# A change to a kernel

A Trainium2 kernel in raw Bass. Each change is traced through the code before it is run; then its result is given, and at the end why.

## The inputs

From the reference program:

~~~python
kernel_name = 'mk_xattn_ffn_d1_seqx_r4_1186a9'
~~~

The reference program's inputs, by name, type and shape:

~~~text
x: float32 [8, 256, 256]
ctx_1024: float32 [8, 77, 256]
mask_BxSxS2_ik1: int32 [8, 256, 77]
L0_xattn_gamma: float32 [256]
L0_xattn_beta: float32 [256]
L0_ffn_w_gate: float32 [256, 8]
L0_ffn_w_gate_up: float32 [8, 256, 2048]
L0_ffn_w_down: float32 [8, 1024, 256]
~~~

## The kernel

This version passes the check below. Parts that the changes do not touch are left out, as marked.

~~~python
from contextlib import ExitStack
import concourse.bass as bass
from concourse import mybir
F32 = mybir.dt.float32
F32R = mybir.dt.float32r
BF16 = mybir.dt.bfloat16
F16 = mybir.dt.float16
I32 = mybir.dt.int32
ALU = mybir.AluOpType
ACT = mybir.ActivationFunctionType
X = mybir.AxisListType.X
P = 128
OFF = -1e36
LOWEST = -3e38
# ... lines 15 to 18 left out
def build(nc, x, ctx, mask, gamma, beta, w_gate, w_gate_up, w_down, out):
    B, S, D = x.shape
    T = ctx.shape[1]
    E, _, F2 = w_gate_up.shape
    F = F2 // 2
    KD = D // P
    TOK = B * S
    NT = TOK // P
    TPB = S // P
    NBLK = block_count(TOK, E)
    HALF = F // 2
    CH = HALF // P
    TE = T + E
    PIECE = 4 * D
    PIECES = (KD * F2 + F // P * D) // PIECE
# ... lines 34 to 40 stand in the diff
    REGION = FULL * P
    VAL = D + 1 + E
# ... lines 43 to 49 stand in the diff
    ctx_t = ctx.rearrange("b t d -> t b d")
    out_t = out[0:TOK, :].rearrange("(b p j) d -> p b j d", b=B, j=TPB)
    rows_d = nc.dram_tensor("rows_d", (TOK + 1 + P, ROW), F32).ap()
    rows_t = rows_d[1:TOK + 1, :].rearrange("(b p j) d -> p b (j d)", b=B, j=TPB)
    with ExitStack() as stack:
        def sb(name, shape, dt=F32):
            return stack.enter_context(nc.sbuf_tensor(name, shape, dt))
        def sem(name):
            return stack.enter_context(nc.semaphore(name))
        ident = sb("ident", [P, P])
        before = sb("before", [P, P], BF16)
        ones = sb("ones", [P, P], BF16)
        ones_f = sb("ones_f", [P, P])
# ... lines 63 to 69 stand in the diff
        empty = sb("empty", [P, ROW])
# ... lines 71 to 73 left out
        gamma_b = sb("gamma_b", [P, ROW])
        beta_b = sb("beta_b", [P, D])
# ... lines 76 to 78 left out
        wg_sb = sb("wg_sb", [P, KD, 3, E])
        x_sb = sb("x_sb", [P, NT, ROW])
        cap = sb("cap", [P, NT, T])
        vals = sb("vals", [T, B, VAL])
        ctx_sum = sb("ctx_sum", [T, B])
# ... lines 84 to 89 stand in the diff
        gated = sb("gated", [P, 2, HALF])
        y_sb = sb("y_sb", [P, 2, D])
        scaled = sb("scaled", [P, 2, TPB, ROW])
        xT = gated[:, :, :].rearrange("p s (j c) -> p s j c", j=TPB * KD)
# ... lines 94 to 97 left out
        rstd = sb("rstd", [P, NT])
# ... lines 99 to 102 left out
        versus = sb("versus", [P, NT // 2, E, E])
        beaten = sb("beaten", [P, NT // 2, E, E])
# ... lines 105 to 115 stand in the diff
        cum_part = sb("cum_part", [P, E, E])
# ... lines 117 to 142 left out
        share_at = sb("share_at", [P, 2])
# ... lines 144 to 146 left out
        tokT_lo = sb("tokT_lo", [P, 2, KD, P], F32R)
# ... lines 148 to 160 stand in the diff
        ps_pT = [bank[i][0:T, 256:512].rearrange("p (j c) -> p j c", j=TPB) for i in (2, 3)]
        ps_att = [bank[i][:, 0:VAL] for i in (4, 5, 6)]
        ps_ctxT = bank[7][:, 0:2 * KD * T].rearrange("p (b k t) -> p b k t", b=2, k=KD)
# ... lines 164 to 168 left out
        ps_token = bank[5][:, 0:P]
# ... lines 170 to 173 left out
        ps_y = bank[7]
# ... lines 175 to 178 left out
        def tiles(b):
            return slice(TPB * b, TPB * (b + 1))
        def span(g):
            return slice(g[0], g[-1] + 1)
        x_in = [sem(f"x_in{b}") for b in range(B)]
        ctx_in = [sem(f"ctx_in{i}") for i in range(2)]
        mask_in = [sem(f"mask_in{i}") for i in range(2)]
        gamma_in = sem("gamma_in")
        beta_in = sem("beta_in")
# ... lines 188 to 191 left out
        zeroed = sem("zeroed")
        const = sem("const")
        begin_set = sem("begin_set")
# ... lines 195 to 205 left out
        ctx_sum_set = sem("ctx_sum_set")
        ctx_mean_set = sem("ctx_mean_set")
        vals_set = sem("vals_set")
        ctxT_ps = sem("ctxT_ps")
# ... lines 210 to 221 stand in the diff
        masked = sem("masked")
        x_gate_set = sem("x_gate_set")
        probs_set = sem("probs_set")
        pT_ps = sem("pT_ps")
# ... lines 226 to 235 left out
        route = sem("route")
        chosen_set = sem("chosen_set")
# ... lines 238 to 244 stand in the diff
        warm_i_set = sem("warm_i_set")
# ... lines 246 to 256 left out
        other_set = sem("other_set")
# ... lines 258 to 266 stand in the diff
        row_var_set = sem("row_var_set")
# ... lines 268 to 278 left out
        down_done = sem("down_done")
        y_low_set = sem("y_low_set")
        y_set = sem("y_set")
        added = sem("added")
        def arrival(b, s):
            return 8 * (b - s) + 16
        def later(b, n):
            return not isinstance(b, int) or b >= n
        def split_high(eng, c):
            eng.wait_ge(raw_in, 16 * (c + 1))
            eng.activation(w2[:, bass.ds(c % (2 * PIECES), 1), :, 0, :].rearrange("p a g d -> p (a g) d"),
                           raw[:, bass.ds(c % RAW, 1)].rearrange("p a g d -> p (a g) d"), ACT.Copy).then_inc(w_hi, 1)
        def split_low(eng, c):
            eng.wait_ge(w_hi, c + 1)
            piece = w2[:, bass.ds(c % (2 * PIECES), 1)]
            eng.tensor_tensor(piece[:, :, :, 1, :].rearrange("p a g d -> p (a g) d"),
                              raw[:, bass.ds(c % RAW, 1)].rearrange("p a g d -> p (a g) d"),
                              piece[:, :, :, 0, :].rearrange("p a g d -> p (a g) d").bitcast(F32),
                              ALU.subtract).then_inc(w_lo, 1)
# ... lines 298 to 360 left out
        @block.gpsimd
# ... lines 362 to 395 stand in the diff
            pool.affine_select(out=up_to[:], in_=up_to[:], compare_op=ALU.is_ge, fill=0.0, base=0,
# ... lines 397 to 412 stand in the diff
            pool.iota(warm_i[:], pattern=[[0, 1]], base=0, channel_multiplier=1).then_inc(warm_i_set, 1)
            pool.iota(block_start[:], pattern=[[P, NBLK]], base=0, channel_multiplier=0,
# ... lines 415 to 441 stand in the diff
                    pool.wait_ge(lead_set, b - 1)
# ... lines 443 to 448 stand in the diff
                pool.tensor_tensor(row_rstd[:, s:s + 1], row_var[:, s:s + 1], neg_half[:, 0:1], ALU.pow).then_inc(row_rstd_set, 1)
            def add(b):
                pool.wait_ge(y_set, b + 1)
# ... lines 452 to 461 left out
            pool.wait_ge(rows_out, 16 * B)
            pool.wait_ge(gather_0_set, 1)
            gather(0, gather_0[:, 0:1])
# ... lines 465 to 472 stand in the diff
            pool.wait_ge(x1_out, 16 * B)
            pool.wait_ge(spare_out, 16)
# ... lines 475 to 480 stand in the diff
            add(NBLK - 1)
            pool.wait_ge(added, 16 * NBLK)
        @block.vector
        def _(dve):
            done = {route: 0, tables: 0, index: 0}
            def after(chain):
                dve.wait_ge(chain, done[chain])
# ... lines 488 to 498 stand in the diff
                    if t % TPB == 0:
                        dve.wait_ge(x_in[t // TPB], 16)
                    dve.bn_stats(stats[:, t, :], x_sb[:, t, 0:D]).then_inc(stats1, 1)
                for t in range(4 * i, 4 * (i + 1)):
                    dve.wait_ge(stats1, t + 1)
                    dve.bn_aggr(mv[:, t, :], stats[:, t, :]).then_inc(mv1, 1)
                dve.wait_ge(mv1, 4 * (i + 1))
# ... lines 506 to 523 stand in the diff
                dve.wait_ge(att_ps, TPB * (b + 1))
                dve.wait_ge(x_gate_set, b + 1)
                for t in range(TPB * b, TPB * (b + 1)):
                    dve.scalar_tensor_tensor(out=z[:, t, :], in0=ps_att[t % 3][:, D + 1:VAL], scalar=att_scale[:, t:t + 1],
                                             in1=x_gate[:, t, :], op0=ALU.mult, op1=ALU.add).then_inc(z_last, 1)
            def scaled_values(b, j):
                t = TPB * b + j
                dve.wait_ge(gamma_in, 16)
                dve.wait_ge(att_scale_set, b + 1)
                dve.wait_ge(att_ps, t + 1)
                if b >= 2:
                    dve.wait_ge(x1_set, b - 1)
                dve.scalar_tensor_tensor(out=scaled[:, b % 2, j, :], in0=ps_att[t % 3][:, 1:VAL], scalar=att_scale[:, t:t + 1],
                                         in1=gamma_b[:], op0=ALU.mult, op1=ALU.mult).then_inc(scaled_set, 1)
            def choose(g):
# ... lines 539 to 552 left out
                dve.tensor_scalar(chosen[:, part, :], losses[:, part, :], 1.5, None, ALU.is_lt).then_inc(chosen_set, 1)
            def slots(i, g):
                n, part = len(g), span(g)
                dve.wait_ge(chosen_set, i + 1)
# ... lines 557 to 589 stand in the diff
                if not isinstance(b, int):
                    dve.sem_inc(row_seen, 1)
                dve.bn_aggr(row_mv[:, s, :], row_stat[:, s, :]).then_inc(row_mv_set, 1)
                dve.wait_ge(top_set, b + 1)
                dve.tensor_scalar(other[:, s:s + 1], own, top[:, s, 0:1], top[:, s, 1:2], ALU.subtract, ALU.subtract).then_inc(other_set, 1)
# ... lines 595 to 602 left out
            def block_experts():
                after(tables)
                start_row = block_start[:].unsqueeze(2).to_broadcast([1, NBLK, E - 1])
                step(tables, dve.tensor_tensor(past[:], start_row, ends_row, ALU.is_ge))
                after(tables)
# ... lines 608 to 649 stand in the diff
            scaled_values(B - 1, 0)
            scaled_values(B - 1, 1)
# ... lines 652 to 663 stand in the diff
            dve.wait_ge(token_ps, len(GROUPS))
            step(index, dve.tensor_scalar(spare_0[:], ps_token[:, 0:1], 0.0, spare_no[:], ALU.is_equal, ALU.mult))
            after(index)
            dve.tensor_tensor(gather_0[:], ps_token[:, 0:1], spare_0[:], ALU.add).then_inc(gather_0_set, 1)
# ... lines 668 to 672 left out
            step(tables, dve.tensor_reduce(ends[:], cum_part[:], X, ALU.add))
            after(tables)
# ... lines 675 to 684 stand in the diff
                                  ALU.subtract).then_inc(tokT_lo_set, 1)
            def gate_half(b, s, h):
# ... lines 687 to 689 left out
                dve.scalar_tensor_tensor(out=act[:, h, :], in0=ps_u[h][:, :], scalar=row_rstd[:, s:s + 1], in1=gated[:, h, :],
                                         op0=ALU.mult, op1=ALU.mult).then_inc(act_set, 1)
            def act_low(b, h):
                dve.wait_ge(aT_hi_set, 2 * b + h + 1)
# ... lines 694 to 699 stand in the diff
                dve.scalar_tensor_tensor(out=y_sb[:, s, :], in0=ps_y[:, 0:D], scalar=share_at[:, s:s + 1],
                                         in1=y_low[:], op0=ALU.mult, op1=ALU.add).then_inc(y_set, 1)
            def expert_of(b):
                return dve.value_load(expert_t[0:1, bass.ds(b, 1)], min_val=0, max_val=E - 1)
            def experts(b, s, last=False, ahead=True):
# ... lines 705 to 714 left out
# ... lines 715 to 720 stand in the diff
            after(index)
            dve.tensor_tensor(gather_i[:], at_blocks, spare_at[:], ALU.add).then_inc(gather_set, 1)
# ... lines 723 to 765 left out
# ... lines 766 to 778 stand in the diff
            def copy_xT(b):
                act_e.wait_ge(xT_ps, b + 1)
                if b >= 2:
# ... lines 782 to 792 stand in the diff
                    act_e.wait_ge(att_ps, TPB * (b - 1))
                act_e.activation(probsT[:, b % 2], ps_pT[b % 2], ACT.Copy).then_inc(pT_set, 1)
            def square(t):
                act_e.wait_ge(att_ps, t + 1)
                if t >= 2:
# ... lines 798 to 844 stand in the diff
            act_e.wait_ge(gather_0_set, 1)
            act_e.activation(packed[:, 0:FULL], ps_token[:, 0:FULL], ACT.Copy).then_inc(packed_set, 1)
# ... lines 847 to 865 left out
            def weigh(b, s):
                act_e.wait_ge(lead_set, b + 1)
                if later(b, 2):
                    act_e.wait_ge(y_set, b - 1)
# ... lines 870 to 881 stand in the diff
                weigh(b, s)
                if not last:
                    tok_high(b + 1, 1 - s)
# ... lines 885 to 891 stand in the diff
# ... lines 892 to 905 left out
# ... lines 906 to 912 stand in the diff
                for _ in range(n):
                    pe.matmul(to[:, :].rearrange("p (a c) -> p a c", a=4), ones[:], ones[:].unsqueeze(1).to_broadcast([P, 4, P]),
                              start=True, stop=True)
            def turn_ctx(g):
                pe.wait_ge(vals_set, 2 * (g + 1))
                if g > 0:
                    pe.wait_ge(ctxg_set, g)
                    spin(1, bank[7])
                for b in range(2):
                    for k in range(KD):
                        ins = pe.transpose(ps_ctxT[:, b, k, :], vals[:, 2 * g + b, 1 + k * P:1 + (k + 1) * P], ident[0:T, 0:T])
                ins.then_inc(ctxT_ps, 1)
            def gate_ctx(g):
                pe.wait_ge(ctxT_set, g + 1)
                pe.wait_ge(wg_set, 2)
                for b in range(2):
                    for k in range(KD):
                        ins = pe.matmul(ps_ctxg[:, b, :], ctxT[:, 2 * g + b, k, 0:T], wg_sb[:, k, 1, :], start=(k == 0), stop=(k == KD - 1))
                ins.then_inc(ctxg_ps, 1)
            def turn_x(b):
                pe.wait_ge(x_in[b], 16)
                if b >= 2:
                    pe.wait_ge(xT_set, b - 1)
                    spin(1, bank[b % 2])
                for j in range(TPB):
                    for k in range(KD):
                        ins = pe.transpose(ps_xT[b % 2][:, KD * j + k, :], x_sb[:, TPB * b + j, k * P:(k + 1) * P], ident[:])
                ins.then_inc(xT_ps, 1)
            def logits(b):
# ... lines 942 to 958 stand in the diff
            def values(b):
# ... lines 960 to 963 left out
                for j in range(TPB):
# ... lines 965 to 968 left out
                    spin(1, bank[4 + t % 3])
# ... lines 970 to 976 stand in the diff
                    pe.wait_ge(rank_read, i)
                pe.wait_ge(chosen_set, i + 1)
                for t in g:
                    pe.matmul(ps_rank[:, t, :], before[:], chosen[:, t, :], start=False, stop=True, skip_group_check=True)
                    ins = pe.matmul(ps_rank[:, t + 1:NT + 1, :], ones[:], chosen[:, t, :].unsqueeze(1).to_broadcast([P, NT - t, E]),
# ... lines 982 to 997 stand in the diff
                ins = pe.matmul(ps_colsum, ones_f[:], w_gate_sb[:, k, :], start=(k == 0), stop=(k == KD - 1))
            ins.then_inc(colsum_ps, 1)
# ... lines 1000 to 1002 left out
# ... lines 1003 to 1029 stand in the diff
            pe.wait_ge(scaled_set, NT)
            spin(3, bank[1])
            tokens(0, GROUPS[0])
            tokens(1, GROUPS[1])
# ... lines 1034 to 1043 stand in the diff
            spin(4, bank[1])
# ... lines 1045 to 1054 stand in the diff
                if later(b, 1):
                    pe.wait_ge(tokT_lo_set, b)
                for k in range(KD):
                    ins = pe.transpose(ps_tokT[:, k * P:(k + 1) * P], tok[:, s, k * P:(k + 1) * P], ident[:])
# ... lines 1059 to 1144 left out
    B, S, D = inputs["x"].shape
# ... lines 1146 to 1149 left out
~~~

## The check

Each version is built for the chip and then run in the instruction-level simulator with its race detector on. The run must end, and the outputs must be finite and agree with the reference within bounds. A version can fail by a data race, a semaphore race, a deadlock, NaN or inf, wrong values, a read of memory that it has not written, or a refusal by the build. The simulator fills memory that was never written with NaN and refuses most reads of bytes that still belong to an earlier tile.

## Change 1, to the kernel above

~~~diff
--- before.py
+++ after.py
@@ -34,7 +34,9 @@
     GU = KD * F2 // PIECE
     RAW = 3
     ROW = D + E
-    BY_ACT = NT - 5
+    BY_ACT = NT - 1
+    MASKED = -2.0 ** 119
+    ROUND = 1.5 * 2.0 ** 30
     QUOTA = 2
     PAIRS = B // 2
     FULL = TOK // P
@@ -43,7 +45,7 @@
     EPS_COL = 16.0 * EPS ** 0.5
     COLS = NBLK + FULL + 1
     GROUPS = [range(0, 4), range(4, 8), range(8, NT - 2), range(NT - 2, NT)]
-    assert NBLK % 2 == 1 and HALF == 512 and TPB == 2 and KD == 2 and F == PIECE and D == 2 * P and D == 16 ** 2
+    assert PIECES % RAW == 0 and NBLK % 2 == 1 and HALF == 512 and TPB == 2 and KD == 2 and F == PIECE and D == 2 * P and D == 16 ** 2
     assert E * FULL == P and TOK <= 2048 and NT == 16
     x_t = x.rearrange("b (p j) d -> p b j d", j=TPB)
     mask_t = mask.rearrange("b (p j) t -> p b (j t)", j=TPB)
@@ -63,7 +65,10 @@
         up_to = sb("up_to", [P, E, E])
         least = sb("least", [P, E, E])
         neg_half = sb("neg_half", [P, NT])
-        count_to = sb("count_to", [P, P], F16)
+        ident_b = sb("ident_b", [P, P], BF16)
+        neg_count = sb("neg_count", [P, P], F16)
+        count_hi = sb("count_hi", [P, P])
+        neg_number = sb("neg_number", [P, NT])
         number = sb("number", [P, NT])
         spare_no = sb("spare_no", [P, 1])
         begin = sb("begin", [P, (NT + 1) * E])
@@ -84,6 +89,7 @@
         ctx_mean = sb("ctx_mean", [T, B])
         ctxT = sb("ctxT", [P, B, KD, TE])
         probs = sb("probs", [P, 2, TPB, T])
+        most = sb("most", [P, NT])
         neg_max = sb("neg_max", [P, NT])
         tok = sb("tok", [P, 2, ROW])
         act = sb("act", [P, 2, HALF])
@@ -105,11 +111,10 @@
         losses = sb("losses", [P, NT, E])
         chosen = sb("chosen", [P, NT, E], BF16)
         slot_c = sb("slot_c", [P, NT, E])
-        last_slot = sb("last_slot", [P, NT])
         both = sb("both", [P, NT])
-        slot_i = sb("slot_i", [P, NT, 2], I32)
-        parts_i = sb("parts_i", [P, 2, NT, 2], I32)
-        parts = sb("parts", [P, 2, NT, 2])
+        slot = sb("slot", [P, NT, 2])
+        neg_lo = sb("neg_lo", [P, NT, 2])
+        hi = sb("hi", [P, NT, 2])
         count_up = sb("count_up", [P, E], I32)
         blocks_i = sb("blocks_i", [P, E], I32)
         padded = sb("padded", [P, E])
@@ -148,13 +153,18 @@
         aT_hi = sb("aT_hi", [P, 2, CH, P], F32R)
         aT_lo = sb("aT_lo", [P, 2, CH, P], F32R)
         y_low = sb("y_low", [P, D])
+        share_beta = sb("share_beta", [P, 2, D])
         silu_ready = sb("silu_ready", [P, 1])
         row_stat = sb("row_stat", [P, 2, 6])
         row_mv = sb("row_mv", [P, 2, 2])
         row_var = sb("row_var", [P, 2])
         row_rstd = sb("row_rstd", [P, 2])
-        place_sel = sb("place_sel", [P, 2 * NT, P], F16)
+        place_early = act[:, :, :].rearrange("p h f -> p (h f)").bitcast(F16).rearrange("p (n c) -> p n c", c=P)
+        place_late = sb("place_late", [P, NT, P], F16)
         token_sel = sb("token_sel", [P, 2 * NT, P], F16)
+        def place_sel(t):
+            return (place_early if t < NT // 2 else place_late)[:, 2 * t % NT:2 * t % NT + 2, :]
+        ban = sb("ban", [P, NT, T], BF16)
         bank = [stack.enter_context(nc.psum_tensor(f"bank{i}", [P, 512], F32)) for i in range(8)]
         ps_xT = [bank[i][:, :].rearrange("p (j c) -> p j c", j=TPB * KD) for i in (0, 1)]
         ps_logit = [bank[i][:, 0:TPB * TE].rearrange("p (j t) -> p j t", j=TPB) for i in (2, 3)]
@@ -210,12 +220,12 @@
         ctxT_set = sem("ctxT_set")
         ctxg_ps = sem("ctxg_ps")
         ctxg_set = sem("ctxg_set")
-        cap_set = sem("cap_set")
+        ban_set = sem("ban_set")
+        most_set = sem("most_set")
         stats1 = sem("stats1")
         mv1 = sem("mv1")
         var1 = sem("var1")
         rstd1 = sem("rstd1")
-        xb_set = sem("xb_set")
         xT_ps = sem("xT_ps")
         xT_set = sem("xT_set")
         logit_ps = sem("logit_ps")
@@ -238,7 +248,8 @@
         begin_ps = sem("begin_ps")
         rank_ps = sem("rank_ps")
         rank_read = sem("rank_read")
-        sel_set = sem("sel_set")
+        token_set = sem("token_set")
+        last_place = sem("last_place")
         parts_set = sem("parts_set")
         apart_set = sem("apart_set")
         place_set = sem("place_set")
@@ -258,9 +269,11 @@
         lead_set = sem("lead_set")
         odds_set = sem("odds_set")
         share_set = sem("share_set")
+        share_beta_set = sem("share_beta_set")
         w_hi = sem("w_hi")
         w_lo = sem("w_lo")
         tok_in = [sem(f"tok_in{i}") for i in range(2)]
+        tok_beta = sem("tok_beta")
         row_stats_set = sem("row_stats_set")
         row_mv_set = sem("row_mv_set")
         row_seen = sem("row_seen")
@@ -362,34 +375,28 @@
         def _(pool):
             pool.memset(ident[:], 0.0).then_inc(zeroed, 1)
             pool.memset(before[:], 0.0).then_inc(zeroed, 1)
+            pool.memset(ident_b[:], 0.0).then_inc(zeroed, 1)
             pool.memset(up_to[:], 1.0).then_inc(zeroed, 1)
             pool.memset(least[:], 0.0).then_inc(zeroed, 1)
             pool.memset(ones[:], 1.0).then_inc(const, 1)
             pool.memset(ones_f[:], 1.0).then_inc(const, 1)
             pool.memset(neg_half[:], -0.5).then_inc(const, 1)
-            pool.wait_ge(zeroed, 4)
+            pool.wait_ge(zeroed, 5)
             pool.affine_select(out=ident[:], in_=ident[:], compare_op=ALU.not_equal, fill=1.0, base=0,
                                pattern=[[-1, P]], channel_multiplier=1).then_inc(const, 1)
-            def caps(i):
-                pool.wait_ge(mask_in[min(i, 1)], 16)
-                part = cap[:, 4 * i:4 * (i + 1), :]
-                pool.tensor_scalar(part, part.bitcast(I32), 0.0, -OFF, ALU.is_equal, ALU.mult).then_inc(cap_set, 1)
             def x_rstd(i):
                 pool.wait_ge(var1, i + 1)
                 pool.tensor_tensor(rstd[:, 4 * i:4 * (i + 1)], var_eps[:, 4 * i:4 * (i + 1)], neg_half[:, 0:4],
                                    ALU.pow).then_inc(rstd1, 1)
-            def add_beta(b):
-                pool.wait_ge(xT_ps, b + 1)
-                pool.tensor_tensor(x_sb[:, tiles(b), 0:D], x_sb[:, tiles(b), 0:D], beta_b[:].unsqueeze(1).to_broadcast([P, TPB, D]),
-                                   ALU.add).then_inc(xb_set, 1)
             def scales(b):
                 pool.wait_ge(squared, TPB * (b + 1))
                 pool.tensor_tensor(att_scale[:, tiles(b)], att_var[:, tiles(b)], neg_half[:, 0:TPB], ALU.pow).then_inc(att_scale_set, 1)
             def x1(b):
                 pool.wait_ge(scaled_set, TPB * (b + 1))
-                pool.wait_ge(xb_set, b + 1)
                 pool.wait_ge(x_gate_set, b + 1)
                 pool.tensor_tensor(x_sb[:, tiles(b), :], scaled[:, b % 2], x_sb[:, tiles(b), :], ALU.add).then_inc(x1_set, 1)
+            pool.affine_select(out=ident_b[:], in_=ident_b[:], compare_op=ALU.not_equal, fill=1.0, base=0,
+                               pattern=[[-1, P]], channel_multiplier=1).then_inc(const, 1)
             pool.affine_select(out=before[:], in_=before[:], compare_op=ALU.is_ge, fill=1.0, base=0,
                                pattern=[[-1, P]], channel_multiplier=1).then_inc(const, 1)
             pool.memset(vals[:, :, 0:1], EPS_COL).then_inc(eps_col_set, 1)
@@ -397,16 +404,18 @@
                                pattern=[[1, E], [-1, E]], channel_multiplier=0).then_inc(const, 1)
             pool.affine_select(out=least[:], in_=least[:], compare_op=ALU.is_ge, fill=TINY, base=-1,
                                pattern=[[1, E], [-1, E]], channel_multiplier=0).then_inc(const, 1)
-            pool.iota(count_to[:], pattern=[[1, P]], base=0, channel_multiplier=0,
+            pool.iota(neg_count[:], pattern=[[-1, P]], base=0, channel_multiplier=0,
+                      allow_small_or_imprecise_dtypes=True).then_inc(const, 1)
+            pool.iota(count_hi[:], pattern=[[P, P]], base=int(ROUND), channel_multiplier=0,
                       allow_small_or_imprecise_dtypes=True).then_inc(const, 1)
             pool.memset(begin[:], 0.0).then_inc(begin_set, 1)
             pool.wait_ge(begin_set, 1)
             pool.iota(begin[:, 0:NT * E].rearrange("p (n e) -> p n e", e=E), pattern=[[0, NT], [REGION // P, E]], base=0,
                       channel_multiplier=0, allow_small_or_imprecise_dtypes=True).then_inc(begin_set, 1)
-            pool.wait_ge(begin_set, 2)
-            pool.tensor_scalar(begin[:, 0:NT * E], begin[:, 0:NT * E], 1.0 / P, None, ALU.add).then_inc(begin_set, 1)
             pool.iota(number[:].rearrange("p (b j) -> p b j", j=TPB), pattern=[[S, B], [1, TPB]], base=1, channel_multiplier=TPB,
                       allow_small_or_imprecise_dtypes=True).then_inc(const, 1)
+            pool.iota(neg_number[:].rearrange("p (b j) -> p b j", j=TPB), pattern=[[-S, B], [-1, TPB]], base=-1,
+                      channel_multiplier=-TPB, allow_small_or_imprecise_dtypes=True).then_inc(const, 1)
             pool.memset(gamma_b[:, D:ROW], 1.0).then_inc(const, 1)
             pool.iota(spare_no[:], pattern=[[0, 1]], base=TOK + 1, channel_multiplier=1,
                       allow_small_or_imprecise_dtypes=True).then_inc(const, 1)
@@ -415,27 +424,19 @@
                       allow_small_or_imprecise_dtypes=True).then_inc(const, 1)
             pool.memset(packed[:], 0.0).then_inc(packed_zero, 1)
             pool.memset(empty[:], 0.0).then_inc(empty_set, 1)
-            pool.wait_ge(const, 12)
+            pool.wait_ge(const, 15)
             pool.wait_ge(centred_set, 1)
             pool.tensor_copy(ctxT[:, :, :, T:TE], wg_sb[:, :, 0, :].unsqueeze(1).to_broadcast([P, B, KD, E])).then_inc(ctxw_set, 1)
-            caps(0)
             x_rstd(0)
-            caps(1)
             x_rstd(1)
-            pool.wait_ge(beta_in, 16)
-            add_beta(0)
             scales(0)
-            caps(2)
             x_rstd(2)
-            add_beta(1)
+            x1(0)
             scales(1)
-            x1(0)
-            caps(3)
             x_rstd(3)
             for b in range(2, B):
-                add_beta(b)
+                x1(b - 1)
                 scales(b)
-                x1(b - 1)
             def gather(b, at):
                 if b >= 2:
                     pool.wait_ge(tokT_ps, b - 1)
@@ -443,6 +444,10 @@
                 pool.indirect_dma_start(
                     out=tok[:, b % 2, :], out_offset=None,
                     in_=rows_d, in_offset=bass.IndirectOffsetOnAxis(ap=at, axis=0)).then_inc(tok_in[b % 2], 16)
+            def add_beta(b):
+                pool.wait_ge(beta_in, 16)
+                pool.wait_ge(tok_in[b % 2], arrival(b, b % 2))
+                pool.tensor_tensor(tok[:, b % 2, 0:D], tok[:, b % 2, 0:D], beta_b[:], ALU.add).then_inc(tok_beta, 1)
             def row_scale(b):
                 pool.wait_ge(row_var_set, b + 1)
                 s = b % 2
@@ -465,8 +470,11 @@
             row_scale(0)
             pool.wait_ge(gather_set, 1)
             gather(1, gather_i[:, 1:2])
+            pool.wait_ge(tok_beta, 1)
+            add_beta(1)
             row_scale(1)
             gather(2, gather_i[:, 2:3])
+            add_beta(2)
             row_scale(2)
             pool.wait_ge(warm_in, 16)
             pool.wait_ge(out_set, 1)
@@ -475,6 +483,7 @@
             for b in range(1, NBLK):
                 if b + 2 < NBLK:
                     gather(b + 2, gather_i[:, b + 2:b + 3])
+                    add_beta(b + 2)
                 add(b - 1)
                 if b + 2 < NBLK:
                     row_scale(b + 2)
@@ -488,11 +497,15 @@
             def step(chain, ins):
                 ins.then_inc(chain, 1)
                 done[chain] += 1
-            def ctx_means(b0, b1):
-                dve.wait_ge(ctx_in[0 if b0 == 0 else 1], 16)
+            def ctx_means(i, b0, b1):
+                dve.wait_ge(ctx_in[min(i, 1)], 16)
                 dve.tensor_reduce(ctx_sum[:, b0:b1], vals[:, b0:b1, 1:D + 1], X, ALU.add).then_inc(ctx_sum_set, 1)
-                dve.wait_ge(ctx_sum_set, 1 if b0 == 0 else 2)
+                dve.wait_ge(ctx_sum_set, i + 1)
                 dve.tensor_scalar(ctx_mean[:, b0:b1], ctx_sum[:, b0:b1], -1.0 / D, None, ALU.mult).then_inc(ctx_mean_set, 1)
+            def bans(i, b0, b1):
+                dve.wait_ge(mask_in[i], 16)
+                part = slice(TPB * b0, TPB * b1)
+                dve.tensor_scalar(ban[:, part, :], cap[:, part, :].bitcast(I32), 0.0, MASKED, ALU.is_equal, ALU.mult).then_inc(ban_set, 1)
             def x_stats(i):
                 four = slice(4 * i, 4 * (i + 1))
                 for t in range(4 * i, 4 * (i + 1)):
@@ -506,18 +519,14 @@
                 dve.tensor_scalar(var_eps[:, four], mv[:, four, 1], EPS, None, ALU.add).then_inc(var1, 1)
             def masked_logits(b):
                 dve.wait_ge(logit_ps, b + 1)
-                dve.wait_ge(cap_set, b // 2 + 1)
-                dve.wait_ge(rstd1, b // 2 + 1)
-                if b >= 2:
-                    dve.wait_ge(pT_ps, b - 1)
-                for j in range(TPB):
-                    t = TPB * b + j
-                    dve.tensor_tensor_reduce(out=probs[:, b % 2, j, :], in0=ps_logit[b % 2][:, j, 0:T], in1=cap[:, t, :],
-                                             scale=rstd[:, t:t + 1], scalar=-LOWEST, op0=ALU.add, op1=ALU.min,
-                                             accum_out=neg_max[:, t:t + 1]).then_inc(masked, 1)
+                dve.tensor_reduce(most[:, tiles(b)], ps_logit[b % 2][:, :, 0:T], X, ALU.max).then_inc(most_set, 1)
                 dve.wait_ge(bias_set, 1)
                 dve.tensor_tensor(x_gate[:, tiles(b), :], ps_logit[b % 2][:, :, T:TE], over_t(bias_g[:], TPB),
                                   ALU.add).then_inc(x_gate_set, 1)
+                dve.wait_ge(most_set, b + 1)
+                dve.wait_ge(rstd1, b // 2 + 1)
+                dve.scalar_tensor_tensor(out=neg_max[:, tiles(b)], in0=most[:, tiles(b)], scalar=-1.0, in1=rstd[:, tiles(b)],
+                                         op0=ALU.mult, op1=ALU.mult).then_inc(masked, 1)
             def last_gates():
                 b = B - 1
                 dve.wait_ge(att_scale_set, b + 1)
@@ -557,33 +566,34 @@
                 dve.wait_ge(rank_ps, i + 1)
                 dve.tensor_tensor(slot_c[:, part, :], ps_rank[:, part, :], chosen[:, part, :], ALU.mult).then_inc(rank_read, 1)
                 dve.wait_ge(rank_read, i + 1)
-                step(route, dve.tensor_reduce(last_slot[:, part], slot_c[:, part, :], X, ALU.max))
+                step(route, dve.tensor_reduce(slot[:, part, 1], slot_c[:, part, :], X, ALU.max))
                 step(route, dve.tensor_reduce(both[:, part], slot_c[:, part, :], X, ALU.add))
                 after(route)
-                step(route, dve.scalar_tensor_tensor(out=slot_i[:, part, 0], in0=both[:, part], scalar=-1.0, in1=last_slot[:, part],
-                                                     op0=ALU.add, op1=ALU.subtract))
-                step(route, dve.tensor_scalar(slot_i[:, part, 1], last_slot[:, part], -1.0, None, ALU.add))
+                step(route, dve.tensor_tensor(slot[:, part, 0], both[:, part], slot[:, part, 1], ALU.subtract))
                 after(route)
-                step(route, dve.tensor_scalar(parts_i[:, 0, part, :], slot_i[:, part, :], P - 1, None, ALU.bitwise_and))
-                step(route, dve.tensor_scalar(parts_i[:, 1, part, :], slot_i[:, part, :], P.bit_length() - 1, None,
-                                              ALU.arith_shift_right))
+                step(route, dve.tensor_scalar(hi[:, part, :], slot[:, part, :], 0.5 - P / 2, ROUND, ALU.add, ALU.add))
                 after(route)
-                step(route, dve.tensor_copy(parts[:, :, part, :], parts_i[:, :, part, :]))
-                if 1 <= i < 3:
-                    after(route)
-                    dve.sem_inc(parts_set, 1)
+                dve.scalar_tensor_tensor(out=neg_lo[:, part, :], in0=hi[:, part, :], scalar=-ROUND, in1=slot[:, part, :],
+                                         op0=ALU.add, op1=ALU.subtract).then_inc(parts_set, 1)
             def select(g):
+                n, part = len(g), span(g)
                 after(route)
-                for t in g:
+                dve.tensor_tensor(token_sel[:, 2 * g[0]:2 * (g[-1] + 1), :].rearrange("p (n c) q -> p n c q", c=2),
+                                  count_hi[:].unsqueeze(1).unsqueeze(1).to_broadcast([P, n, 2, P]),
+                                  hi[:, part, :].unsqueeze(3).to_broadcast([P, n, 2, P]), ALU.is_equal).then_inc(token_set, 1)
+            def last_places():
+                dve.wait_ge(parts_set, len(GROUPS))
+                for t in range(BY_ACT, NT):
                     for c in range(2):
-                        if t >= BY_ACT:
-                            dve.tensor_scalar(place_sel[:, 2 * t + c, :], count_to[:], parts[:, 0, t, c:c + 1], None, ALU.is_equal
-                                              ).then_inc(sel_set, 1)
-                        dve.tensor_scalar(token_sel[:, 2 * t + c, :], count_to[:], parts[:, 1, t, c:c + 1], number[:, t:t + 1],
-                                          ALU.is_equal, ALU.mult).then_inc(sel_set, 1)
+                        dve.tensor_scalar(place_sel(t)[:, c, :], neg_count[:], neg_lo[:, t, c:c + 1], number[:, t:t + 1], ALU.is_equal, ALU.mult
+                                          ).then_inc(last_place, 1)
             def row_stats(b, s, e):
                 own = tok[:, s, bass.ds(D + e, 1)]
-                dve.wait_ge(tok_in[s], arrival(b, s))
+                if isinstance(b, int) and b == 0:
+                    dve.wait_ge(tok_in[0], 16)
+                    dve.wait_ge(beta_in, 16)
+                    dve.tensor_tensor(tok[:, 0, 0:D], tok[:, 0, 0:D], beta_b[:], ALU.add).then_inc(tok_beta, 1)
+                dve.wait_ge(tok_beta, b + 1)
                 dve.bn_stats(row_stat[:, s, :], tok[:, s, 0:D]).then_inc(row_stats_set, 1)
                 dve.max(top[:, s, :], tok[:, s, D:ROW]).then_inc(top_set, 1)
                 dve.wait_ge(row_stats_set, b + 1)
@@ -608,42 +618,42 @@
                 step(tables, dve.tensor_reduce(expert_f[:], past[:], X, ALU.add))
                 after(tables)
                 step(tables, dve.tensor_copy(expert_t[:], expert_f[:]))
-            ctx_means(0, 2)
+            ctx_means(0, 0, 2)
             dve.wait_ge(colsum_ps, 1)
             dve.scalar_tensor_tensor(out=wg_sb[:, :, 0, :], in0=ps_colsum.unsqueeze(1).to_broadcast([P, KD, E]), scalar=-1.0 / D,
                                      in1=w_gate_sb[:], op0=ALU.mult, op1=ALU.add).then_inc(centred_set, 1)
             dve.wait_ge(centred_set, 1)
             dve.wait_ge(cols_in, 32 * KD)
-            dve.scalar_tensor_tensor(out=wg_sb[:, :, 1, :], in0=wg_sb[:, :, 0, :], scalar=-16.0,
+            dve.scalar_tensor_tensor(out=wg_sb[:, :, 1, :], in0=wg_sb[:, :, 0, :], scalar=16.0,
                                      in1=gamma_c[:].unsqueeze(2).to_broadcast([P, KD, E]), op0=ALU.mult, op1=ALU.mult).then_inc(wg_set, 1)
             dve.tensor_tensor(wg_sb[:, :, 2, :], wg_sb[:, :, 0, :], beta_c[:].unsqueeze(2).to_broadcast([P, KD, E]),
                               ALU.mult).then_inc(wg_set, 1)
+            ctx_means(1, 2, 4)
+            bans(0, 0, 2)
             x_stats(0)
-            ctx_means(2, B)
             dve.wait_ge(bias_ps, 1)
             dve.tensor_copy(bias_g[:], ps_bias).then_inc(bias_set, 1)
-            x_stats(1)
             masked_logits(0)
-            x_stats(2)
-            masked_logits(1)
-            x_stats(3)
-            for b in range(2, B):
-                scaled_values(b - 2, 0)
-                masked_logits(b)
-                scaled_values(b - 2, 1)
-                if 3 <= b < 3 + RAW:
-                    split_low(dve, b - 3)
-                if b == 5:
-                    dve.wait_ge(const, 12)
+            ctx_means(2, 4, B)
+            bans(1, 2, B)
+            for i in range(B + 1):
+                if i >= 2:
+                    scaled_values(i - 2, 0)
+                    scaled_values(i - 2, 1)
+                if i + 1 < B:
+                    masked_logits(i + 1)
+                if i < 3:
+                    x_stats(i + 1)
+                if 3 <= i < 6:
+                    split_low(dve, i - 3)
+                if i == 5:
                     choose(GROUPS[0])
-                if b == 6:
+                if i == 6:
                     choose(GROUPS[1])
-                if b == 7:
+                if i == 7:
                     slots(0, GROUPS[0])
-            scaled_values(B - 2, 0)
-            scaled_values(B - 2, 1)
+                    select(GROUPS[0])
             slots(1, GROUPS[1])
-            select(GROUPS[0])
             select(GROUPS[1])
             choose(GROUPS[2])
             last_gates()
@@ -652,12 +662,11 @@
             slots(2, GROUPS[2])
             choose(GROUPS[3])
             dve.wait_ge(scaled_set, NT)
-            dve.wait_ge(xb_set, B)
             dve.tensor_tensor(x_sb[:, tiles(B - 1), 0:D], scaled[:, (B - 1) % 2, :, 0:D], x_sb[:, tiles(B - 1), 0:D], ALU.add).then_inc(x1_last, 1)
-            select(GROUPS[2][:3])
+            select(GROUPS[2])
             slots(3, GROUPS[3])
-            select(GROUPS[2][3:])
             select(GROUPS[3])
+            last_places()
             step(tables, dve.tensor_scalar(count_up[:], ps_count, float(P - 1), None, ALU.add))
             after(tables)
             step(tables, dve.tensor_scalar(blocks_i[:], count_up[:], P.bit_length() - 1, None, ALU.arith_shift_right))
@@ -675,10 +684,9 @@
             step(tables, dve.tensor_tensor(start_f[:], ends[:], padded[:], ALU.subtract))
             after(tables)
             dve.tensor_scalar(start_i[:], start_f[:], 1.0 / P, None, ALU.mult).then_inc(start_set, 1)
-            split_low(dve, RAW)
-            split_low(dve, RAW + 1)
+            block_experts()
+            split_low(dve, 3)
             row_stats(0, 0, 0)
-            block_experts()
             def tok_low(b, s):
                 dve.wait_ge(tokT_hi_set, b + 1)
                 dve.tensor_tensor(tokT_lo[:, s], ps_tokT.rearrange("p (k c) -> p k c", k=KD), tokT_hi[:, s].bitcast(F32),
@@ -694,6 +702,12 @@
                 dve.tensor_tensor(aT_lo[:, h], ps_aT[h][:, :].rearrange("p (k c) -> p k c", k=CH), aT_hi[:, h].bitcast(F32),
                                   ALU.subtract).then_inc(aT_lo_set, 1)
             def weighted(b, s):
+                dve.wait_ge(share_beta_set, b + 1)
+                dve.wait_ge(down_done, 2 * b + 2)
+                if later(b, 1):
+                    dve.wait_ge(y_set, b)
+                dve.scalar_tensor_tensor(out=y_low[:], in0=ps_y[:, D:2 * D], scalar=share_at[:, s:s + 1], in1=share_beta[:, s, :],
+                                         op0=ALU.mult, op1=ALU.add).then_inc(y_low_set, 1)
                 if later(b, 2):
                     dve.wait_ge(added, 16 * (b - 1))
                 dve.wait_ge(y_low_set, b + 1)
@@ -715,6 +729,7 @@
                 if not last:
                     split_due(dve, pieces, split_low)
             tok_low(0, 0)
+            split_low(dve, 4)
             dve.wait_ge(packed_set, E)
             at_blocks = packed[:, 0:NBLK]
             step(index, dve.tensor_scalar(spare_at[:], at_blocks, 0.0, spare_no[:], ALU.is_equal, ALU.mult))
@@ -766,13 +781,14 @@
         @block.scalar
         def _(act_e):
             act_e.dma_start(vals[:, 0:2, 1:D + 1], ctx_t[:, 0:2, :]).then_inc(ctx_in[0], 16)
+            act_e.dma_start(vals[:, 2:B, 1:D + 1], ctx_t[:, 2:B, :]).then_inc(ctx_in[1], 16)
             act_e.dma_start(cap[:, 0:4, :].rearrange("p (b j) t -> p b (j t)", j=TPB).bitcast(I32), mask_t[:, 0:2, :]).then_inc(mask_in[0], 16)
             def centre(b):
-                act_e.wait_ge(ctx_mean_set, 1 if b < 2 else 2)
+                act_e.wait_ge(ctx_mean_set, min(b // 2, 2) + 1)
                 act_e.activation(vals[:, b, 1:D + 1], vals[:, b, 1:D + 1], ACT.Identity, bias=ctx_mean[:, b:b + 1]).then_inc(vals_set, 1)
             def copy_ctxT(g):
                 act_e.wait_ge(ctxT_ps, g + 1)
-                act_e.activation(ctxT[:, 2 * g:2 * g + 2, :, 0:T], ps_ctxT, ACT.Copy, scale=-1.0 / 16).then_inc(ctxT_set, 1)
+                act_e.activation(ctxT[:, 2 * g:2 * g + 2, :, 0:T], ps_ctxT, ACT.Copy, scale=1.0 / 16).then_inc(ctxT_set, 1)
             def copy_ctxg(g):
                 act_e.wait_ge(ctxg_ps, g + 1)
                 act_e.activation(vals[:, 2 * g:2 * g + 2, D + 1:VAL], ps_ctxg, ACT.Copy).then_inc(ctxg_set, 1)
@@ -782,11 +798,12 @@
                     act_e.wait_ge(logit_ps, b - 1)
                 act_e.activation(xT[:, b % 2], ps_xT[b % 2], ACT.Copy).then_inc(xT_set, 1)
             def exps(b):
-                act_e.wait_ge(masked, TPB * (b + 1))
+                act_e.wait_ge(masked, b + 1)
+                act_e.wait_ge(x_gate_set, b + 1)
                 for j in range(TPB):
                     t = TPB * b + j
-                    part = probs[:, b % 2, j, :]
-                    act_e.activation(part, part, ACT.Exp, bias=neg_max[:, t:t + 1], scale=-1.0).then_inc(probs_set, 1)
+                    act_e.activation(probs[:, b % 2, j, :], ps_logit[b % 2][:, j, 0:T], ACT.Exp, bias=neg_max[:, t:t + 1],
+                                     scale=rstd[:, t:t + 1]).then_inc(probs_set, 1)
             def copy_pT(b):
                 act_e.wait_ge(pT_ps, b + 1)
                 if b >= 2:
@@ -798,47 +815,52 @@
                     act_e.wait_ge(squared, t - 1)
                 act_e.activation(tok[:, t % 2, 0:D + 1], ps_att[t % 3][:, 0:D + 1], ACT.Square, scale=1.0 / 16,
                                  accum_out=att_var[:, t:t + 1]).then_inc(squared, 1)
+            act_e.dma_start(cap[:, 4:NT, :].rearrange("p (b j) t -> p b (j t)", j=TPB).bitcast(I32), mask_t[:, 2:B, :]).then_inc(mask_in[1], 16)
+            act_e.dma_start(gamma_b[:, 0:D], gamma.partition_broadcast(P)).then_inc(gamma_in, 16)
             centre(0)
             centre(1)
-            act_e.dma_start(vals[:, 2:B, 1:D + 1], ctx_t[:, 2:B, :]).then_inc(ctx_in[1], 16)
-            act_e.dma_start(cap[:, 4:NT, :].rearrange("p (b j) t -> p b (j t)", j=TPB).bitcast(I32), mask_t[:, 2:B, :]).then_inc(mask_in[1], 16)
-            act_e.dma_start(gamma_b[:, 0:D], gamma.partition_broadcast(P)).then_inc(gamma_in, 16)
+            copy_xT(0)
             copy_ctxT(0)
-            copy_xT(0)
             copy_ctxg(0)
+            centre(2)
+            centre(3)
+            copy_xT(1)
             for i in range(B + 1):
+                g = i // 2 + 1
                 if i >= 1:
                     copy_pT(i - 1)
-                if i + 1 < B:
-                    copy_xT(i + 1)
-                g = i // 2 + 1
+                if i < B:
+                    exps(i)
+                if i + 2 < B:
+                    copy_xT(i + 2)
                 if g < PAIRS:
                     if i % 2 == 0:
-                        centre(2 * g)
-                        centre(2 * g + 1)
                         copy_ctxT(g)
                     else:
                         copy_ctxg(g)
-                if i < B:
-                    exps(i)
+                if 1 <= i < 3:
+                    centre(2 * i + 2)
+                    centre(2 * i + 3)
                 if i >= 1:
                     square(TPB * (i - 1))
                     square(TPB * (i - 1) + 1)
-                if 2 <= i < 2 + RAW:
+                if 2 <= i < 5:
                     split_high(act_e, i - 2)
             def places(i, g):
                 act_e.wait_ge(parts_set, i + 1)
                 for t in g:
                     for c in range(2):
-                        act_e.activation(place_sel[:, 2 * t + c, :], count_to[:], ACT.Abs, bias=parts[:, 0, t, c:c + 1], scale=-1.0
+                        act_e.activation(place_sel(t)[:, c, :], neg_count[:], ACT.Abs, bias=neg_lo[:, t, c:c + 1], scale=-1.0
                                          ).then_inc(apart_set, 1)
-                part = place_sel[:, 2 * g[0]:2 * (g[-1] + 1), :]
-                act_e.wait_ge(apart_set, 2 * (g[-1] + 1))
-                act_e.activation(part, part, ACT.Relu, bias=1.0, scale=-1.0).then_inc(place_set, 1)
-            places(0, range(0, GROUPS[1][-1] + 1))
-            split_high(act_e, RAW)
-            places(1, range(GROUPS[2][0], BY_ACT))
-            for c in range(GU, PIECES):
+                for t in g:
+                    part = place_sel(t)
+                    act_e.wait_ge(apart_set, 2 * (t + 1))
+                    act_e.activation(part, part, ACT.Relu, bias=number[:, t:t + 1], scale=neg_number[:, t:t + 1]).then_inc(place_set, 1)
+            places(0, GROUPS[0])
+            places(1, GROUPS[1])
+            places(2, GROUPS[2])
+            places(3, range(GROUPS[3][0], BY_ACT))
+            for c in range(3, PIECES):
                 split_high(act_e, c)
             act_e.activation(silu_ready[:], neg_half[:, 0:1], ACT.Silu)
             act_e.wait_ge(packed_zero, 1)
@@ -870,12 +892,8 @@
                 act_e.activation(odds[:, s:s + 1], lead[:, s:s + 1], ACT.Tanh, scale=row_rstd[:, s:s + 1]).then_inc(odds_set, 1)
                 act_e.wait_ge(odds_set, b + 1)
                 act_e.activation(share_at[:, s:s + 1], odds[:, s:s + 1], ACT.Copy, bias=0.5, scale=0.5).then_inc(share_set, 1)
-            def low_result(b, s):
                 act_e.wait_ge(share_set, b + 1)
-                act_e.wait_ge(down_done, 2 * b + 2)
-                if later(b, 1):
-                    act_e.wait_ge(y_set, b)
-                act_e.activation(y_low[:], ps_y[:, D:2 * D], ACT.Copy, scale=share_at[:, s:s + 1]).then_inc(y_low_set, 1)
+                act_e.activation(share_beta[:, s, :], beta_b[:], ACT.Copy, scale=share_at[:, s:s + 1]).then_inc(share_beta_set, 1)
             def experts(b, s, last=False):
                 silu(b, s, 0)
                 act_high(b - 1, 1)
@@ -885,7 +903,6 @@
                     pieces = pieces_due(act_e, b)
                 silu(b, s, 1)
                 act_high(b, 0)
-                low_result(b - 1, 1 - s)
                 if not last:
                     split_due(act_e, pieces, split_high)
             tok_high(0, 0)
@@ -906,7 +923,6 @@
             experts(NBLK - 2, 1)
             experts(NBLK - 1, 0, last=True)
             act_high(NBLK - 1, 1)
-            low_result(NBLK - 1, 0)
         @block.tensor
         def _(pe):
             def spin(n, to):
@@ -942,17 +958,19 @@
                 pe.wait_ge(xT_set, b + 1)
                 pe.wait_ge(ctxT_set, b // 2 + 1)
                 pe.wait_ge(ctxw_set, 1)
+                pe.wait_ge(ban_set, min(b // 2, 1) + 1)
                 if b >= 2:
                     pe.wait_ge(pT_set, b - 1)
                     spin(1, bank[2 + b % 2])
                 for j in range(TPB):
                     for k in range(KD):
-                        ins = pe.matmul(ps_logit[b % 2][:, j, :], xT[:, b % 2, KD * j + k, :], ctxT[:, b, k, :],
-                                        start=(k == 0), stop=(k == KD - 1))
+                        pe.matmul(ps_logit[b % 2][:, j, :], xT[:, b % 2, KD * j + k, :], ctxT[:, b, k, :],
+                                  start=(k == 0), stop=False, skip_group_check=True)
+                    ins = pe.matmul(ps_logit[b % 2][:, j, 0:T], ident_b[:], ban[:, TPB * b + j, :], start=False, stop=True,
+                                    skip_group_check=True)
                 ins.then_inc(logit_ps, 1)
             def turn_probs(b):
                 pe.wait_ge(probs_set, TPB * (b + 1))
-                pe.wait_ge(x_gate_set, b + 1)
                 for j in range(TPB):
                     ins = pe.transpose(ps_pT[b % 2][:, j, :], probs[:, b % 2, j, :], ident[:])
                 ins.then_inc(pT_ps, 1)
@@ -970,7 +988,7 @@
                     pe.matmul(ps_att[t % 3], probsT[:, b % 2, j, :], vals[:, b, :], start=True, stop=True).then_inc(att_ps, 1)
             def ranks(i, g):
                 if i == 0:
-                    pe.wait_ge(begin_set, 3)
+                    pe.wait_ge(begin_set, 2)
                     pe.wait_ge(ctxg_set, PAIRS)
                     pe.matmul(bank[7][:, 0:(NT + 1) * E], ones_f[:], begin[:], start=True, stop=True, skip_group_check=True)
                 else:
@@ -982,16 +1000,17 @@
                                     start=False, stop=True, skip_group_check=True)
                 ins.then_inc(rank_ps, 1)
             def tokens(i, g):
-                if i < 3:
-                    pe.wait_ge(place_set, max(i, 1))
+                pe.wait_ge(token_set, i + 1)
                 for t in g:
+                    if t < BY_ACT:
+                        pe.wait_ge(place_set, t + 1)
+                    else:
+                        pe.wait_ge(last_place, 2 * (t - BY_ACT + 1))
                     for c in range(2):
-                        n = 2 * t + c
-                        pe.wait_ge(sel_set, n + 1 + max(n + 1 - 2 * BY_ACT, 0))
-                        ins = pe.matmul(ps_token, place_sel[:, n, :], token_sel[:, n, :], start=(n == 0), stop=True,
+                        ins = pe.matmul(ps_token, place_sel(t)[:, c, :], token_sel[:, 2 * t + c, :], start=(t == 0 and c == 0), stop=True,
                                         skip_group_check=True)
                 ins.then_inc(token_ps, 1)
-            pe.wait_ge(const, 4)
+            pe.wait_ge(const, 5)
             spin(12, bank[0])
             pe.wait_ge(wg_in, 16)
             for k in range(KD):
@@ -1003,27 +1022,31 @@
             for k in range(KD):
                 ins = pe.matmul(ps_bias, ones_f[:], wg_sb[:, k, 2, :], start=(k == 0), stop=(k == KD - 1))
             ins.then_inc(bias_ps, 1)
+            turn_x(1)
             gate_ctx(0)
+            logits(0)
             for i in range(B + 1):
-                if i >= 1:
-                    turn_probs(i - 1)
-                if i + 1 < B:
-                    turn_x(i + 1)
-                if i < B:
-                    logits(i)
                 g = i // 2 + 1
-                if g < PAIRS:
-                    if i % 2 == 0:
-                        turn_ctx(g)
-                    else:
-                        gate_ctx(g)
+                if i + 2 < B:
+                    turn_x(i + 2)
                 if i >= 1:
                     values(i - 1)
-                if i >= 6 and i < 8:
-                    ranks(i - 6, GROUPS[i - 6])
-            for n in range(0, 2 * GROUPS[2][0], 4):
-                pe.wait_ge(sel_set, n + 1)
-                spin(2, bank[1])
+                if g < PAIRS and i % 2 == 0:
+                    turn_ctx(g)
+                if i + 1 < B:
+                    logits(i + 1)
+                if g < PAIRS and i % 2 == 1:
+                    gate_ctx(g)
+                if i < B:
+                    turn_probs(i)
+                if i == 6:
+                    ranks(0, GROUPS[0])
+                if i == 7:
+                    ranks(1, GROUPS[1])
+            pe.wait_ge(token_set, 1)
+            spin(3, bank[1])
+            pe.wait_ge(token_set, 2)
+            spin(3, bank[1])
             ranks(2, GROUPS[2])
             pe.wait_ge(z_last, TPB)
             spin(3, bank[1])
@@ -1034,10 +1057,7 @@
             pe.wait_ge(rank_read, 3)
             spin(4, bank[1])
             ranks(3, GROUPS[3])
-            spin(3, bank[1])
-            for n in range(2 * GROUPS[2][0], 2 * GROUPS[3][0], 4):
-                pe.wait_ge(sel_set, n + 1)
-                spin(2, bank[1])
+            spin(4, bank[1])
             tokens(2, GROUPS[2])
             spin(2, bank[1])
             tokens(3, GROUPS[3])
@@ -1045,10 +1065,12 @@
             pe.wait_ge(gather_0_set, 1)
             spin(4, bank[1])
             pe.wait_ge(start_set, 1)
-            spin(4, bank[1])
-            pe.wait_ge(w_lo, RAW + 1)
+            spin(6, bank[1])
+            pe.wait_ge(w_lo, 4)
             spin(3, bank[1])
             pe.wait_ge(tok_in[0], 16)
+            spin(2, bank[1])
+            pe.wait_ge(row_stats_set, 1)
             spin(2, bank[1])
             def turn_tok(b, s):
                 pe.wait_ge(tok_set, b + 1)
~~~

### Trace

1. Hunks in order.
- Constants: `BY_ACT = NT - 1`, `MASKED`, `ROUND`, a divisibility assert.
- Buffers: `ident_b`, `neg_count`, `count_hi`, `neg_number`, `most`, `slot`, `neg_lo`, `hi`, `share_beta`, `ban`; `place_sel` becomes `place_early` (a view of `act`) and `place_late`.
- Semaphores: `ban_set`, `most_set`, `token_set`, `last_place`, `share_beta_set`, `tok_beta` in; `cap_set`, `xb_set`, `sel_set` out.
- Pool: new constants, `caps` gone, `add_beta` moved to gathered `tok`, `x1` reordered.
- DVE: three `ctx_means`, `bans`, new `masked_logits`, rounding split of slots, wide `select`, `last_places`, beta in `row_stats(0)`, `y_low` in `weighted`.
- ACT: DMA order, signs, `exps` from PSUM, `places`, `share_beta`.
- PE: mask matmul into `ps_logit`, reordered loop, new `tokens` waits.

2. Constant counts. `zeroed` now has ident, before, ident_b, up_to, least: 5, matching the wait. `const`: ones, ones_f, neg_half, ident, ident_b reach 5, then before, up_to, least, neg_count, count_hi, number, neg_number, gamma_b, spare_no, block_start reach 15. PE's 5 covers `ident_b`. DVE loses `dve.wait_ge(const, 12)`: can `choose` read `least` early? Pool waits `const` 15 before `x_rstd(0)`, and `masked_logits(0)` waits `rstd1` 1, so DVE is ordered behind all fifteen; ACT inherits that through `masked`, PE's `before` through `chosen_set`. Closed.

3. `begin` loses its 1/P. The ones matmul then gives e*REGION rather than e*REGION+1. `slot[..., 1]` is the max and `slot[..., 0]` is sum minus max; unchosen entries are 0 and slots are nonnegative, so slot 0 survives. `begin_set` is now memset plus iota, 2, as PE waits.

4. Slot split. `ROUND` is 1.5*2^30, where an fp32 ulp is 128. Slot 0: -63.5 rounds to block 0; slot 127: 63.5 to 0; slot 128: 64.5 to 1. No tie exists. `hi` is ROUND+128q; `count_hi` holds ROUND+128k, exact and below 2^31. `neg_lo = (hi - ROUND) - slot` is -(slot mod 128). Both ALU stages are fp32, as the Trainium skill (VectorE page) states. Correct.

5. Selections. `token_sel` is 1 at hi==count_hi. ACT writes |count-lo|, then Relu(number*(1-distance)): number at 0 distance, 0 elsewhere; numbers up to 2048 are exact in F16. DVE's tile 15 compares `neg_count` with `neg_lo` times `number`. The product with 1 gives number at [lo, hi]. The select operands have three free dims, as the unchanged copy into `ctxT` has.

6. Place slots. `2 * t % NT`: t=0 gives 0:2, t=7 gives 14:16 of `place_early` (`act`: 2*512*4 bytes = 16*128 F16); t=8 wraps to 0:2 in `place_late`, t=15 to 14:16. Is `act` overwritten early? `gate_half` needs `ps_u`, a PE result issued after all `tokens`, in PE program order. `place_set` 1..15 is met by `t + 1`; `last_place` needs 2*(15-15+1)=2. `parts_set` rises once per group, to 4; `apart_set` is 2(t+1) in order.

7. Mask matmul. For j=0: k=0 starts, k=1 adds, the `ident_b` matmul adds `ban` on 0:T. For j=1 the start clears the bank's bits, but not j=0's finished data, as the Trainium skill (PSUM page) states. `ban_set` min(b//2,1)+1 is 1 for b=0,1 and 2 after, matching two `bans`. -2^119 is exact in BF16.

8. Logit readers. DVE reads the bank for `most` and `x_gate`; ACT's `exps` waits `masked` b+1 and `x_gate_set` b+1, so no two engines meet in the bank. PE's `turn_probs` writes columns 256:512 of that bank after `probs_set` 2(b+1). `logits(b+2)` waits `pT_set` b+1, behind `copy_pT(b)`. `probs[b%2]` is rewritten by `exps(b)` after `copy_pT(b-1)` saw `pT_ps` b. Closed.

9. Softmax values. Scale rstd and bias -most*rstd give the same exponent as before; both sign flips agree (1/16 times 16). A doubt: in a row with every entry masked, whether a fused multiply-add leaves a residue of 2^119*rstd is not worked out here. Whether such rows exist lies with `setup_inputs`, which is not printed. That remains a risk, not a finding.

10. Loop order, first trips. ACT before the loop: centre 0,1, copy_xT(0), copy_ctxT(0), copy_ctxg(0), centre 2,3, copy_xT(1). PE: turn_x(1), gate_ctx(0), logits(0). DVE has made ctx_means 0,1 and ban 0 before `masked_logits(0)`. PE i=0: turn_x(2) (`xT_set` 1), turn_ctx(1) (`vals_set` 4, `ctxg_set` 1), logits(1), turn_probs(0). ACT i=0: exps(0), copy_xT(2) (`logit_ps` 1), copy_ctxT(1). No cycle. PE i=1: logits(2) uses `ctxT_set` 2 from ACT i=0; then gate_ctx(1) feeds ACT's copy_ctxg(1).

11. Middle and last trips. DVE i=2: scaled(0) needs `att_scale_set` 1, from squares in ACT i=1, whose exps(1) needed DVE i=0. Pool order x_rstd(2), x1(0), scales(1) needs `scaled_set` 2, given at DVE i=2; masked_logits(4) at i=3 needs `rstd1` 3, posted before x1(0). masked_logits(6) at i=5 needs `rstd1` 4, after scales(1). scaled(3) at i=5 needs `x1_set` 2, Pool's x1(1) after scaled(1) at i=3. turn_ctx(3) at i=4 needs `vals_set` 8, centred at ACT i=2. DVE i=7 slots(0) needs PE i=6 ranks(0); ranks(1) needs `rank_read` 1. DVE i=8 does scaled(6), which Pool's x1(6) awaits. Closes without a deadlock.

12. Bank placement: `turn_x(1)` now writes bank 1 right after the bias matmul. Where `ps_colsum`, `ps_bias` and `ps_ctxg` lie is left out, so bank sharing there cannot be checked.

13. Moved beta. x1 and rows lack beta; `tok` gets it after the gather, and each output row gets the sum of share*beta, the shares being 0.5±0.5tanh, summing to 1. `tok_beta`: DVE gives the first, Pool waits 1 before its own. `arrival`: b=1 gives 16, b=2 gives 32. Pool's gather and `add_beta` precede nothing DVE needs earlier, since `gather(b+2)` already waits `tokT_ps`.

14. `weighted` reads one PSUM input per instruction. ACT overwrites `share_beta[s]` in `weigh(b)` after `y_set` b-1, past block b-2's read. `y_low` reuse waits `y_set` b, its read waits `y_low_set`. ACT reads `beta_b` after `lead_set`, which follows DVE's `beta_in` wait.

15. Weight pieces: 6 per expert. ACT splits 0..2 in the loop and 3..5 after; DVE gives `w_lo` 3 in the loop, the fourth before row_stats(0), meeting PE's `w_lo` 4, and piece 4 after tok_low(0,0). PE's added `row_stats_set` 1 needs gather 0 and DVE's `beta_in` wait. Space: place storage falls 4096 bytes while ban, share_beta and tables add about as much; small.

16. Weighing: no fault followed to failure. The riskiest new access is ACT's `exps` read of `ps_logit` beside DVE's reads, closed by `act_e.wait_ge(x_gate_set, b + 1)`. The residual doubts are fully masked rows and the unprinted bank map. Forecast: it passes.

Verdict before the run: it passes the check (chance of passing: 77 in 100).

### Result

The version passed the check.

## Why change 1 passed

A near version failed with a data race:

~~~text
RaceCondition: Single-core race (core 0)
READ(neg_lo) without proper synchronization with prior op WRITE(neg_lo) which is DVE instruction #137, but this READ is only synchronized with DVE instructions through #136.
Prior Instruction I-1195 : DVE TensorScalarPtr wait:S[route]>=28 out=[dt.float32@neg_lo_set+28:[[32, 128], [1, 4]]] in=[dt.float32@hi_set+28:[[32, 128], [1, 4]], -1073741824, dt.float32@slot_set+28:[[32, 128], [1, 4]]] op0=AluOpType.add reverse0=False op1=AluOpType.subtract reverse1=False apply_transpose=False is_tensor_scalar_addr=False is_scalar_tensor_tensor=True is_tensor_tensor_scan=False negate_second_output=False  update:S[parts_set]++1
[cut]
~~~

From that version to this one:

~~~diff
--- before.py
+++ after.py
@@ -37,5 +37,5 @@
     BY_ACT = NT - 1
     MASKED = -2.0 ** 119
-    ROUND = 2.0 ** 30
+    ROUND = 1.5 * 2.0 ** 30
     QUOTA = 2
     PAIRS = B // 2
@@ -484,7 +484,7 @@
                 if b + 2 < NBLK:
                     gather(b + 2, gather_i[:, b + 2:b + 3])
+                    add_beta(b + 2)
                 add(b - 1)
                 if b + 2 < NBLK:
-                    add_beta(b + 2)
                     row_scale(b + 2)
             add(NBLK - 1)
@@ -583,4 +583,5 @@
                                   hi[:, part, :].unsqueeze(3).to_broadcast([P, n, 2, P]), ALU.is_equal).then_inc(token_set, 1)
             def last_places():
+                dve.wait_ge(parts_set, len(GROUPS))
                 for t in range(BY_ACT, NT):
                     for c in range(2):
@@ -665,6 +666,6 @@
             select(GROUPS[2])
             slots(3, GROUPS[3])
+            select(GROUPS[3])
             last_places()
-            select(GROUPS[3])
             step(tables, dve.tensor_scalar(count_up[:], ps_count, float(P - 1), None, ALU.add))
             after(tables)
@@ -829,15 +830,16 @@
                 if i >= 1:
                     copy_pT(i - 1)
-                if g < PAIRS and i % 2 == 1:
-                    copy_ctxg(g)
                 if i < B:
                     exps(i)
                 if i + 2 < B:
                     copy_xT(i + 2)
-                if g < PAIRS and i % 2 == 0:
-                    copy_ctxT(g)
-                if i == 0:
-                    for b in range(4, B):
-                        centre(b)
+                if g < PAIRS:
+                    if i % 2 == 0:
+                        copy_ctxT(g)
+                    else:
+                        copy_ctxg(g)
+                if 1 <= i < 3:
+                    centre(2 * i + 2)
+                    centre(2 * i + 3)
                 if i >= 1:
                     square(TPB * (i - 1))
~~~

The easiest place to break is a DVE read straight after a DVE write. `slots(3, GROUPS[3])` ends by writing `neg_lo`, and that write increments `parts_set`, not `route`. `last_places` then uses `neg_lo[:, t, c:c+1]` as a pointer scalar for tile 15, so `after(route)` cannot cover it. The line that does is `dve.wait_ge(parts_set, len(GROUPS))`: four groups, four increments.

The near version lacked that wait and ran `last_places()` directly after `slots(3, GROUPS[3])`. Its message names the write I-1195: offset 28 in a row of 32, four elements, which is tiles 14 and 15, with update `parts_set`. The read was synchronized only through DVE #136, while the write is #137. The reading instruction is cut off; likely it is the `tensor_scalar` in `last_places`, because ACT's `places` waits `parts_set` at `i + 1`.

The rule comes from the message and from the Trainium skill's VectorE page: program order does not make a same-engine read-after-write safe, and a [P,1] value used as the next op's scalar was measured stale. The page says one intervening DVE op also removes that staleness. Moving `select(GROUPS[3])` ahead supplies one, but its `after(route)` waits on the other semaphore, so the added wait is the ordering. The move alone was not run.

On a chip. No chip run of this version is shown, and a pass in the simulator leaves that open.

The trace in hindsight. The forecast was right. Step 6 came nearest: it counted `parts_set` to 4, but never quoted the DVE wait on it or asked whether DVE may read its own `neg_lo` write, so the main risk stayed unexamined. Steps 10 and 11 recount correctly and hold up the no-deadlock finding. Step 12 rested on left-out bank lines; step 14's `lead_set` producer is left out. The result settles, for the tested inputs, step 9's masked-row doubt and, for the checker, step 12's bank doubt and the space total.

To carry over. When a change moves work so that one DVE instruction reads as a pointer scalar what an earlier DVE instruction wrote, check which semaphore that write increments and that the reader waits on that one, or has another wait or an explicit drain that covers the write; a wait on a neighbouring chain whose counted increments are older than the write does not.
